# A change to a kernel

A Trainium2 kernel in raw Bass. Each change is traced through the code before it is run; then its result is given, and at the end why.

## The inputs

From the reference program:

~~~python
kernel_name = 'mk_decoder_preln_d1_seqx_r4_0e5453'
~~~

The reference program's inputs, by name, type and shape:

~~~text
x: float32 [8, 512, 256]
ctx_1024: float32 [8, 512, 256]
L0_attn_W_A: float32 [16, 256]
L0_attn_W_V: float32 [256, 256]
L0_attn_W_O: float32 [256, 256]
L0_attn_b_O: float32 [256]
L0_xattn_WK: float32 [256, 256]
L0_xattn_WV: float32 [256, 256]
L0_xattn_WQ: float32 [256, 256]
L0_ffn_router_w: float32 [256, 16]
L0_ffn_wg_r: float32 [16, 256, 64]
L0_ffn_wu_r: float32 [16, 256, 64]
L0_ffn_wd_r: float32 [16, 64, 256]
L0_ffn_wg_s: float32 [2, 256, 128]
L0_ffn_wu_s: float32 [2, 256, 128]
L0_ffn_wd_s: float32 [2, 128, 256]
~~~

## The kernel

This version passes the check below. Parts that the changes do not touch are left out, as marked.

~~~python
from contextlib import ExitStack
import concourse.bass as bass
from concourse import mybir
P = 128
ALU = mybir.AluOpType
ACT = mybir.ActivationFunctionType
AX = mybir.AxisListType
F32 = mybir.dt.float32
F16 = mybir.dt.float16
BF16 = mybir.dt.bfloat16
U32 = mybir.dt.uint32
I32 = mybir.dt.int32
B, S, E = 8, 512, 256
H, D = 16, 16
NE, MR = 16, 64
C = S // P
K2 = E // P
NSH = 2
PAIRS = NE * MR // P
MID = NSH + PAIRS
PAD = P
ZROW = PAD + S
# ... lines 23 to 30 left out
X_MIX = 64.0
X_QK = 1024.0
X_Q = 256.0
# ... lines 34 to 41 stand in the diff
CONTEXT_AT = {5: (4, (0, 1)), 6: (4, (2, 3)), 7: (5, (0, 1)), 8: (5, (2,))}
CONTEXT_BEFORE = {3: (3, (2,)), 4: (3, (3,))}
SAME_PAIR = {5: 2, 6: 4, 7: 6}
# ... lines 45 to 48 left out
    def __init__(self, sem, per_round, before=0):
        self.sem, self.per_round, self.before = sem, per_round, before
    def at(self, n, count):
        return n * self.per_round + (count + self.before)
class Banks:
    def __init__(self, order, banks, ready, taken):
        assert len(order) % 2 == 0
        self.order, self.banks = order, banks
        self.reached = {}
        n = len(order)
        self.ready, self.taken = Signal(ready, n, n), Signal(taken, n, n)
    def bank(self, use):
        return self.banks[self.order.index(use) % 2]
    def is_ready(self, it, use):
        return self.ready.at(it, self.order.index(use) + 1)
    def was_ready(self, it, use):
        return self.ready.at(it, self.order.index(use) + 1 - len(self.order))
    def is_taken(self, it, use):
        return self.taken.at(it, self.order.index(use) + 1)
    def is_free(self, it, use):
        return self.taken.at(it, self.order.index(use) - 1)
    def reach(self, eng, signal, it, use=None):
        key = (id(eng), signal is self.ready)
        at = self.reached.get(key, 0)
# ... lines 73 to 85 left out
def three_passes(pe, out, stationary, moving, start, stop, **kw):
    pe.matmul(out, stationary[0], moving[0], start=start, stop=False, **kw)
    pe.matmul(out, stationary[0], moving[1], start=False, stop=False, **kw)
    return pe.matmul(out, stationary[1], moving[0], start=False, stop=stop, **kw)
def decoder_layer(nc, x, xr, ctxT, wa, wv, wo, bo, wq, wk, wvx, rw, gu_s, wd_s, gu_r, wd_r, out):
    with ExitStack() as ctx:
        def sb(name, shape, dt=F32):
            return ctx.enter_context(nc.sbuf_tensor(name, shape, dt))
        def bank(name, shape=(P, 512), dt=F32):
            return ctx.enter_context(nc.psum_tensor(name, list(shape), dt))
        def sem(name):
            return ctx.enter_context(nc.semaphore(name))
        def sig(name, per_batch, before=0):
            return Signal(sem(name), per_batch, before)
# ... lines 100 to 106 left out
        w_r = sb("w_r", [P, 2, K2, NE], F16)
# ... lines 108 to 130 left out
        val = sb("val", [P, 2, C, E], F16)
        cT_in = sb("cT_in", [P, K2, S])
        cT = sb("cT", [P, 2, K2, S], F16)
        mix = sb("mix", [P, K2, 2, C, P], F16)
        mixT_by_k = sb("mixT", [P, K2, 2, S], F16)
        mixT = mixT_by_k[:].rearrange("p k a s -> p a k s")
        vx = sb("vx", [P, 2, C, E], F16)
        qT = sb("qT", [P, 2, K2, S], F16)
        x_res = sb("x_res", [P, C, E])
        h2 = sb("h2", [P, C, E])
        h2T = sb("h2T", [P, 2, K2, S], F16)
# ... lines 142 to 144 left out
        s_scaled = sb("s_scaled", [P, C])
        s_rsum = sb("s_rsum", [P, C])
        prob = sb("prob", [P, 2, S])
# ... lines 148 to 154 stand in the diff
        top_f = sb("top_f", [P, C, 2])
        l_shift = sb("l_shift", [P, C, NE])
        l_exp = sb("l_exp", [P, C, NE])
# ... lines 158 to 167 left out
        combT = sb("combT", [NE, S])
        gated = sb("gated", [P, SLOTS, S])
        mid = sb("mid", [P, 2, SLOTS, S], F16)
# ... lines 171 to 193 left out
        pieces += [(names.index("gu_r"), slice(k, k + 1), slice(at, at + NR // 2))
                   for k in range(K2) for at in range(0, NR, NR // 2)]
        pieces += [(names.index("wd_r"), slice(at, at + PAIRS // 2), slice(None)) for at in range(0, PAIRS, PAIRS // 2)]
        borrowed = {"gu_s": (x_out, 0), "wd_s": (h3, 0), "wo": (h3, 2), "wvx": (x_res, 0)}
        stage = sb("stage", [P, sum(k * n for name, _, _, k, n in loads if name not in borrowed)])
        staged, at = {}, 0
        for name, _, _, k, n in loads:
            if name in borrowed:
                buffer, c = borrowed[name]
                flat = buffer[:, c:c + k * n // E].rearrange("p c e -> p (c e)")
# ... lines 204 to 207 left out
        comb_rows = stage[:, 0:PAIRS * S].rearrange("p (q s) -> p q s", q=PAIRS)
        cT_ins = 4 * [cT_in[:], mid[:].rearrange("p a j s -> p (a j s)").bitcast(F32)[:, 0:K2 * S]
                  .rearrange("p (k s) -> p k s", k=K2)]
# ... lines 211 to 217 stand in the diff
                          q_v[1].rearrange("p (a c e) -> p a c e", a=2, c=C)))
        pairs += [pairs[2], pairs[4], pairs[4]]
        pairs[4] = (x_out[:].rearrange("p c e -> p (c e)").bitcast(F16).rearrange("p (a k s) -> p a k s", a=2, k=K2),
                    pairs[4][0].rearrange("p a k s -> p (a k s)").rearrange("p (a c e) -> p a c e", a=2, c=C))
        turned = Banks(TURNED, [bank(f"turned{k}") for k in range(2)], sem("turned_ready"), sem("turned_taken"))
        score = Banks(SCORE, [bank(f"score{k}") for k in range(2)], sem("score_ready"), sem("score_taken"))
        rows = Banks(ROWS, [bank(f"rows{k}") for k in range(2)], sem("rows_ready"), sem("rows_taken"))
        wide = bank("wide", [P, 2, 512])
        comb_dram = nc.dram_tensor("comb_scratch", [NE, S], F32, kind="Internal").ap()
        q_dram = nc.dram_tensor("q_scratch", [B, P, 2 * K2 * S], F16, kind="Internal").ap()
        v_dram = nc.dram_tensor("v_scratch", [B, P, 2 * C * E], F16, kind="Internal").ap()
        z_dram = nc.dram_tensor("z_scratch", [B, 2 * H, ZROW], F16, kind="Internal").ap()
# ... lines 230 to 243 left out
        ctx_stored = [sem(f"ctx_stored{n}") for n in range(B)]
# ... lines 245 to 253 left out
        h_ready = [sig(f"h_ready{n}", 1 if n == 1 else 2, 1) for n in range(3)]
# ... lines 255 to 264 left out
        h1T_hi = sig("h1T_hi", 2)
        h1p_hi = sig("h1p_hi", 1)
# ... lines 267 to 273 stand in the diff
        z_hi = sig("z_hi", 1)
        z_split = sig("z_split", 1)
# ... lines 276 to 303 left out
        def hold(eng, signal, value):
            eng.wait_ge(signal.sem, value)
            eng.sem_inc(held[eng.engine], 1)
        def backwards(row):
            return row.rearrange("p (c t) -> p c t", t=P)[:, :, ::-1]
        def parts(t, *index):
            return [t[(slice(None), a, *index)] for a in range(2)]
# ... lines 311 to 322 left out
        def gate_slot(j, late):
            if late and j >= NSH:
                return toep_flat[:, 0:PAIRS * 2 * S].bitcast(F32)[:, (j - NSH) * S:(j - NSH + 1) * S]
            return gated[:, j % SLOTS]
        def mid_slot(j, half, late):
            if late and j >= NSH:
# ... lines 329 to 334 stand in the diff
            return (pairs[n][1][:, half, 2 * (u - K2):2 * (u - K2) + 2].rearrange("p c e -> p (c e)"), X_VX / X_W)
        block = ctx.enter_context(nc.Block())
        @block.sync
        def _(sp):
            def load_x(b, turned_in=None):
                if turned_in is not None:
                    sp.wait_ge(turned.ready.sem, turned.is_ready(turned_in, "h1.1"))
                elif not isinstance(b, int) or b > 0:
                    sp.wait_ge(h1p_split.sem, h1p_split.at(b - 4, 1))
                rows_of = xr[b].rearrange("(c p) e -> p c e", p=P)
                first = isinstance(b, int) and b == 0
                if first:
                    sp.dma_start(x_in[:, 0:2], rows_of[:, 0:2]).then_inc(half_x[0], 16)
                some = slice(2, C) if first else slice(0, C)
                sp.dma_start(x_in[:, some], rows_of[:, some]).then_inc(x_loaded.sem, 16)
            def load_residual(b):
                if not isinstance(b, int) or b > 0:
                    sp.wait_ge(rows.taken.sem, rows.is_taken(b, "o2"))
                sp.dma_start(x_bo[:], x[b].rearrange("(c p) e -> p c e", p=P)).then_inc(xb_loaded.sem, 16)
            def move_mix(b):
                for g in range(K2):
                    hold(sp, mix_split, mix_split.at(b - 1, g + 1))
                    sp.dma_start(mixT_by_k[:, g].rearrange("p a (c s) -> p (a c) s", s=P),
                                 mix[:, g].rearrange("p a c e -> p (a c e)"), transpose=True).then_inc(mixT_moved[g].sem, 16)
            def move_h1(b):
                sp.wait_ge(rows.ready.sem, rows.is_ready(b - 1, "v2"))
# ... lines 361 to 366 stand in the diff
                sp.dma_start(cT_ins[n], ctxT[n].rearrange("(k p) s -> p k s", p=P)).then_inc(c_loaded[n], 16)
            def store_context(n):
                sp.wait_ge(ctx_taken.sem, ctx_taken.at(n, UNITS))
                for dram, buf, inner in ((q_dram, pairs[n][0], "p a k s -> p (a k s)"),
                                         (v_dram, pairs[n][1], "p a c e -> p (a c e)")):
                    sp.dma_start(dram[n], buf.rearrange(inner)).then_inc(ctx_stored[n], 16)
            def fetch_context(it, b):
                if isinstance(b, int):
                    sp.wait_ge(ctx_stored[b], 32)
                sp.wait_ge(turned.ready.sem, turned.is_ready(it, "p3"))
                sp.dma_start(qT[:].rearrange("p a k s -> p (a k s)"), q_dram[b]).then_inc(ctx_loaded.sem, 16)
                sp.dma_start(vx[:].rearrange("p a c e -> p (a c e)"), v_dram[b]).then_inc(ctx_loaded.sem, 16)
            def spread_comb(it, b):
                sp.wait_ge(turned.taken.sem, turned.is_taken(it, "combT"))
                sp.dma_start(comb_dram, combT[:]).then_inc(comb_stored.sem, 16)
# ... lines 382 to 415 left out
            def iteration(it, f, m, d, n, c=None):
# ... lines 417 to 466 left out
                        load_context(c + 1)
                if f and m:
# ... lines 469 to 474 stand in the diff
            iteration(0, True, False, False, True)
            iteration(1, True, True, False, True)
# ... lines 477 to 480 left out
        def _(pool):
# ... lines 482 to 495 left out
            pool.sem_inc(mid_split.sem, MID)
            def reciprocal_deviation(b, n, half=0):
                some = slice(2 * half, 2 * half + 2) if n == 2 else slice(0, C)
                hold(pool, aggr_done[n], aggr_done[n].at(b, half + 1))
                pool.tensor_scalar(var_eps[n][:, some], mean_var[n][:, some, 1], EPS, X_H ** -2, ALU.add,
                                   ALU.mult).then_inc(eps_added[n].sem, 1)
                pool.wait_ge(eps_added[n].sem, eps_added[n].at(b, half + 1))
                pool.tensor_tensor(rstd[n][:, some], var_eps[n][:, some], minus_half[:, some],
                                   ALU.pow).then_inc(rstd_done[n].sem, 1)
            def make_shift(b):
                pool.tensor_scalar(minus_mean[:, 2:C], mean_var[1][:, 2:C, 0], -1.0, None,
                                   ALU.mult).then_inc(mean_turned.sem, 1)
# ... lines 508 to 513 stand in the diff
                                   ALU.subtract).then_inc(mid_split.sem, 1)
            def finish(it, b):
                for j in range(MID):
# ... lines 517 to 523 left out
            def part_context_columns(n):
                for k in range(K2):
                    pool.wait_ge(c_hi.sem, c_hi.at(n, k + 1))
                    pool.tensor_tensor(cTs[n % 2][:, 1, k], cT_ins[n][:, k], cTs[n % 2][:, 0, k],
                                       ALU.subtract).then_inc(c_split.sem, 1)
            def iteration(it, f, m, d, n, c=None):
# ... lines 530 to 539 left out
                    part_context_columns(2)
                    part_context_columns(3)
                if m:
# ... lines 543 to 548 stand in the diff
                        part_context_columns(1)
                    if first and j in (0, 2):
                        part_context_columns(4 + j // 2)
                    if n and j == (4 if d else 5 if m else 1):
                        reciprocal_deviation(it + 1, 0)
                    if m and j == (7 if first else 5):
                        reciprocal_deviation(it - 1, 2)
                    if m and j == (8 if first else 6):
                        reciprocal_deviation(it - 1, 2, 1)
            for half in range(2):
                some = slice(2 * half, 2 * half + 2)
                aggr, eps, rstd_sem = half_x[2:] if not half else (aggr_done[0].sem, eps_added[0].sem, rstd_done[0].sem)
                pool.wait_ge(aggr, 1)
                pool.sem_inc(held[pool.engine], 1)
                pool.tensor_scalar(var_eps[0][:, some], mean_var[0][:, some, 1], EPS, X_H ** -2, ALU.add,
                                   ALU.mult).then_inc(eps, 1)
                pool.wait_ge(eps, 1)
                pool.tensor_tensor(rstd[0][:, some], var_eps[0][:, some], minus_half[:, some],
# ... lines 567 to 569 left out
        def _(act):
            act.sem_inc(y_stored.sem, 16)
            def part_weights(some):
                for i in some:
# ... lines 574 to 576 left out
                    act.activation(dst[:, 0, k, at], staged[name][:, k, at], ACT.Copy, scale=X_W).then_inc(w_hi, 1)
            def part_product():
                for k in range(K2):
                    act.wait_ge(qk_product, k + 1)
                    act.activation(w_qk[:, 0, k], wide[:, k, 0:E], ACT.Copy,
                                   scale=X_QK / (X_W * X_W * 16)).then_inc(qk_hi, 1)
            def part_turned(it, b, dst, hi, use):
                for k in range(K2):
                    act.wait_ge(turned.ready.sem, turned.is_ready(it, f"{use}.{k}"))
                    act.activation(dst[:, 0, k], turned.bank(f"{use}.{k}")[:], ACT.Copy).then_inc(hi.sem, 1)
            def part_h1(b):
                act.wait_ge(h_ready[0].sem, h_ready[0].at(b, 2))
                if not isinstance(b, int) or b > 3:
# ... lines 590 to 595 stand in the diff
                for c in (2, 3):
                    last = act.activation(h2[:, c], x_res[:, c], ACT.Identity, bias=shift[:, c:c + 1],
                                          scale=rstd[1][:, c:c + 1])
                last.then_inc(h2_normed.sem, 1)
            def take_first_mix(g):
                act.wait_ge(mix_ready.sem, mix_ready.at(0, g + 1))
                act.activation(h2[:, :, P * g:P * g + P], wide[:, g].rearrange("p (c e) -> p c e", c=C), ACT.Copy,
                               scale=X_MIX / (X_Z * X_V)).then_inc(mix_taken, 1)
            def take_mix(b, g):
                act.wait_ge(mix_ready.sem, mix_ready.at(b, g + 1))
                act.activation(mix[:, g, 0].rearrange("p c e -> p (c e)"), wide[:, g], ACT.Copy,
                               scale=X_MIX / (X_Z * X_V)).then_inc(mix_hi.sem, 1)
            def part_values(it, b, c):
                act.wait_ge(rows.ready.sem, rows.is_ready(it, f"v{c}"))
                act.activation(val[:, 0, c:c + 2].rearrange("p c e -> p (c e)"), rows.bank(f"v{c}")[:], ACT.Copy,
                               scale=X_V / (X_H * X_W)).then_inc(val_hi.sem, 1)
            def part_context_columns(n):
# ... lines 613 to 615 left out
                for k in range(K2):
                    act.activation(cTs[n % 2][:, 0, k], cT_ins[n][:, k], ACT.Copy).then_inc(c_hi.sem, 1)
            def part_context(n, units):
                if n in SAME_PAIR and 0 in units:
                    act.wait_ge(ctx_stored[SAME_PAIR[n]], 32)
                for u in units:
                    act.wait_ge(ctx_ready.sem, ctx_ready.at(n, u + 1))
                    dst, scale = context_unit(n, u, 0)
                    act.activation(dst, wide[:, u % 2], ACT.Copy, scale=scale).then_inc(ctx_hi.sem, 1)
# ... lines 625 to 629 left out
            def part_prob(it, b, c):
                act.wait_ge(turned.ready.sem, turned.is_ready(it, f"pt{c}"))
# ... lines 632 to 634 left out
            def tanh(it, b, j, late=False):
                if not late or j < NSH:
                    act.wait_ge(mid_split.sem, mid_split.at(b, j + 1 - SLOTS))
                act.wait_ge(score.ready.sem, score.is_ready(it, f"g{j}"))
                act.activation(gate_slot(j, late), score.bank(f"g{j}")[:], ACT.Tanh,
                               scale=0.5 / (X_H * X_W)).then_inc(tanh_done.sem, 1)
            def part_mid(b, j, late=False):
                act.wait_ge(gated_done.sem, gated_done.at(b, j + 1))
                act.activation(mid_slot(j, 0, late), gate_slot(j, late), ACT.Copy).then_inc(mid_hi.sem, 1)
# ... lines 644 to 660 left out
            def part_z(b):
                if not isinstance(b, int) or b > 0:
                    act.wait_ge(z_stored.sem, z_stored.at(b, 0))
                act.wait_ge(score.taken.sem, score.is_taken(b, "z"))
                act.activation(z_parts[:, 0], z_exp[:], ACT.Copy, scale=z_rsum[:]).then_inc(z_hi.sem, 1)
            def keep_x(b):
                act.wait_ge(h_ready[2].sem, h_ready[2].at(b, 2))
                act.wait_ge(y_stored.sem, y_stored.at(b, 0))
                act.activation(x_out[:], x_res[:], ACT.Copy).then_inc(x_kept.sem, 1)
# ... lines 670 to 673 left out
            def iteration(it, f, m, d, n, c=None):
# ... lines 675 to 708 left out
                if c == 6:
                    act.wait_ge(ctx_stored[4], 32)
# ... lines 711 to 732 left out
                if m:
                    part_turned(it, it - 1, h2T, h2T_hi, "h2")
                if first:
                    part_context(3, (1,))
                if m:
# ... lines 738 to 743 stand in the diff
                        tanh(it, it - 2, j)
                    if d and j == MID - 1:
                        part_mid(it - 2, j - 1)
                    if first and j == AHEAD:
                        act.wait_ge(ctx_stored[1], 32)
                    if m and j < C + AHEAD:
                        part_prob(it, it - 1, j - AHEAD)
                        if first and j in CONTEXT_BEFORE:
# ... lines 752 to 757 stand in the diff
                        part_context_columns(4)
                    if first and j in CONTEXT_AT:
                        k, units = CONTEXT_AT[j]
# ... lines 761 to 770 stand in the diff
                    part_mid(it - 2, MID - 1)
                if n and d:
                    z_powers(it + 1)
                elif n:
                    part_turned(it, it + 1, h1T, h1T_hi, "h1")
            part_weights(range(2))
            part_turned(-1, 0, h1T, h1T_hi, "h1")
# ... lines 778 to 786 left out
        def _(dve):
            turned.begin(dve, turned.taken, "h1.0")
            for banks in (score, rows):
                dve.sem_inc(banks.taken.sem, len(banks.order))
            for n in range(3):
                dve.sem_inc(h_ready[n].sem, 1)
            dve.sem_inc(y_taken.sem, 4)
            def part_weights(some):
                for i in some:
# ... lines 796 to 798 left out
                    dve.scalar_tensor_tensor(dst[:, 1, k, at], staged[name][:, k, at], X_W, dst[:, 0, k, at],
                                             ALU.mult, ALU.subtract).then_inc(w_lo, 1)
            def part_product():
                for k in range(K2):
                    dve.wait_ge(qk_hi, k + 1)
                    dve.scalar_tensor_tensor(w_qk[:, 1, k], wide[:, k, 0:E], X_QK / (X_W * X_W * 16), w_qk[:, 0, k],
                                             ALU.mult, ALU.subtract).then_inc(qk_lo, 1)
# ... lines 806 to 809 left out
            def aggregate(b, n, last, half=0):
                last.then_inc(stats_done[n].sem, 1)
                hold(dve, stats_done[n], stats_done[n].at(b, half + 1))
                for c in range(2 * half, 2 * half + 2) if n == 2 else range(C):
# ... lines 814 to 821 stand in the diff
                                             ALU.subtract, ALU.mult)
                    if c % 2:
                        last.then_inc(h_ready[n].sem, 1)
            def part_turned(it, b, dst, hi, use):
                for k in range(K2):
                    turned.take(dve, it, f"{use}.{k}")
                    dve.wait_ge(hi.sem, hi.at(b, k + 1))
                    dve.tensor_tensor(dst[:, 1, k], turned.bank(f"{use}.{k}")[:], dst[:, 0, k],
                                      ALU.subtract).then_inc(turned.taken.sem, 1)
            def part_h1(b):
                dve.wait_ge(h1p_hi.sem, h1p_hi.at(b - 3, 1))
                hi, lo = (h1p[:, a].rearrange("p k c e -> p c k e") for a in range(2))
                dve.tensor_tensor(lo, x_in[:].rearrange("p c (k e) -> p c k e", k=K2), hi,
                                  ALU.subtract).then_inc(h1p_split.sem, 1)
            def part_mix(b, g):
                dve.wait_ge(mix_hi.sem, mix_hi.at(b - 1, g + 1))
                hi, lo = (mix[:, g, a].rearrange("p c e -> p (c e)") for a in range(2))
                dve.scalar_tensor_tensor(lo, wide[:, g], X_MIX / (X_Z * X_V), hi, ALU.mult,
                                         ALU.subtract).then_inc(mix_split.sem, 1)
            def z_max(b):
                score.take(dve, b, "z")
                dve.wait_ge(score.ready.sem, score.is_ready(b, "z"))
                dve.reduce_max(z_nmax[:], score.bank("z")[0:H, :], AX.X, negate=True).then_inc(z_maxed.sem, 1)
# ... lines 845 to 847 left out
            def part_values(it, b, c):
                rows.take(dve, it, f"v{c}")
                dve.wait_ge(val_hi.sem, val_hi.at(b, c // 2 + 1))
                dve.scalar_tensor_tensor(val[:, 1, c:c + 2].rearrange("p c e -> p (c e)"), rows.bank(f"v{c}")[:],
                                         X_V / (X_H * X_W), val[:, 0, c:c + 2].rearrange("p c e -> p (c e)"),
                                         ALU.mult, ALU.subtract).then_inc(rows.taken.sem, 1)
            def part_context(n, units):
                for u in units:
# ... lines 856 to 858 left out
                    dve.scalar_tensor_tensor(lo, wide[:, u % 2], scale, hi, ALU.mult,
                                             ALU.subtract).then_inc(ctx_taken.sem, 1)
            def score_max(it, b, c):
                score.take(dve, it, f"s{c}")
                dve.wait_ge(score.ready.sem, score.is_ready(it, f"s{c}"))
# ... lines 864 to 874 left out
            def part_prob(it, b, c):
# ... lines 876 to 878 left out
                dve.scalar_tensor_tensor(probT[:, 1, c % 2, 0:n], turned.bank(f"pt{c}")[:, 0:n], X_P,
                                         probT[:, 0, c % 2, 0:n], ALU.mult, ALU.subtract).then_inc(turned.taken.sem, 1)
            def attended(it, c):
                turned.take(dve, it, f"p{c}")
                dve.wait_ge(score.taken.sem, score.is_taken(it, f"s{c}"))
                dve.wait_ge(turned.ready.sem, turned.is_ready(it, f"p{c}"))
                dve.scalar_tensor_tensor(x_res[:, c], turned.bank(f"p{c}")[:, 0:E], s_rsum[:, c:c + 1], x_res[:, c],
                                         ALU.mult, ALU.add).then_inc(turned.taken.sem, 1)
            def open_gate(it, b, j, late=False):
# ... lines 888 to 893 left out
                dve.wait_ge(score.taken.sem, score.is_taken(it, f"g{j}"))
# ... lines 895 to 898 left out
            def pass_gate(it, b, j, late=False):
# ... lines 900 to 902 left out
                dve.wait_ge(rows.ready.sem, rows.is_ready(it, f"u{j}"))
# ... lines 904 to 907 left out
                dve.wait_ge(rows.taken.sem, rows.is_taken(it, f"u{j}"))
                dve.sem_inc(gated_done.sem, 1)
            def weigh_gate(it, b, j):
                loaded = comb_loaded[2 * (j - NSH) // PAIRS]
                dve.wait_ge(loaded.sem, loaded.at(b, 32))
                dve.wait_ge(rows.taken.sem, rows.is_taken(it, f"u{j}"))
# ... lines 914 to 941 left out
            def route(it, b):
                rows.take(dve, it, "logit")
                dve.wait_ge(rows.ready.sem, rows.is_ready(it, "logit"))
# ... lines 945 to 954 left out
                dve.tensor_tensor(e2_in[:], top[:, :, 1], top[:, :, 0], ALU.subtract).then_inc(shifted.sem, 1)
                dve.tensor_tensor(l_shift[:], logit[:], top[:, :, 0:1].to_broadcast([P, C, NE]),
                                  ALU.subtract).then_inc(shifted.sem, 1)
# ... lines 958 to 964 left out
            def part_z(b):
                dve.wait_ge(z_hi.sem, z_hi.at(b, 1))
                dve.scalar_tensor_tensor(z_parts[:, 1], z_exp[:], z_rsum[:], z_parts[:, 0], ALU.mult,
                                         ALU.subtract).then_inc(z_split.sem, 1)
# ... lines 969 to 988 left out
            def take_comb(it):
                turned.take(dve, it, "combT")
                dve.wait_ge(turned.ready.sem, turned.is_ready(it, "combT"))
                dve.tensor_copy(combT[:], turned.bank("combT")[0:NE, :]).then_inc(turned.taken.sem, 1)
# ... lines 993 to 998 left out
            def iteration(it, f, m, d, n, c=None):
# ... lines 1000 to 1053 left out
                if m:
                    dve.wait_ge(x_biased.sem, x_biased.at(it - 1, 1))
                    dve.wait_ge(x_kept.sem, x_kept.at(it - 2, 1))
                    for k in range(0, C, 2):
                        rows.take(dve, it, f"o{k}")
                        dve.wait_ge(rows.ready.sem, rows.is_ready(it, f"o{k}"))
# ... lines 1060 to 1133 left out
                            part_h1(it + 1)
                if not d:
                    for banks in (score, rows):
# ... lines 1137 to 1144 stand in the diff
                    score.reach(dve, score.taken, it)
                    z_max(it + 1)
                elif n:
                    part_turned(it, it + 1, h1T, h1T_hi, "h1")
                for banks in (turned, score) if d and not n else (turned,):
                    banks.reach(dve, banks.taken, it)
                if d and not (isinstance(it, int) and it == B):
                    add_y(it - 2)
            for half in range(2):
                loaded, stats_sem, aggr = half_x[0:3] if not half else (x_loaded.sem, stats_done[0].sem, aggr_done[0].sem)
                dve.wait_ge(loaded, 16)
                statistics(0, x_in, range(2 * half, 2 * half + 2)).then_inc(stats_sem, 1)
                dve.wait_ge(stats_sem, 1)
                dve.sem_inc(held[dve.engine], 1)
                for c in range(2 * half, 2 * half + 2):
                    last = dve.bn_aggr(mean_var[0][:, c], stats[0][:, c])
                last.then_inc(aggr, 1)
            for half in range(2):
                dve.wait_ge(rstd_done[0].sem if half else half_x[4], 1)
# ... lines 1164 to 1166 left out
                last.then_inc(h_ready[0].sem, 1)
# ... lines 1168 to 1180 left out
        def _(pe):
            turned.begin(pe, turned.ready, "h1.0")
            for banks in (score, rows):
                pe.sem_inc(banks.ready.sem, len(banks.order))
# ... lines 1185 to 1192 left out
            def turn_halves(it, use, src, made, b, second=None):
                pe.wait_ge(turned.taken.sem, turned.is_free(it, f"{use}.1"))
                turned.fill(pe, it, f"{use}.0")
                turned.reached[(id(pe), True)] = turned.order.index(f"{use}.1") + 1
                for c in range(C):
                    if c % 2 == 0:
                        if second and c:
                            pe.wait_ge(second.sem, second.at(b, 1))
                        else:
                            pe.wait_ge(made.sem, made.at(b, c // 2 + 1))
                    for k in range(K2):
                        last = pe.transpose(turned.bank(f"{use}.{k}")[:, P * c:P * c + P], src[:, c, P * k:P * k + P],
                                            ident[:])
                        if c == C - 1:
                            last.then_inc(turned.ready.sem, 1)
# ... lines 1208 to 1215 left out
            def project_mix(it, first):
                for use in ("o0", "o2"):
                    rows.fill(pe, it, use)
                    for k in range(K2):
                        if use == "o0" and first:
                            pe.wait_ge(turned.taken.sem, turned.is_taken(it, f"mix.{k}"))
# ... lines 1222 to 1229 left out
            def context(n, units):
                if 0 in units:
                    pe.wait_ge(c_split.sem, c_split.at(n, K2))
                for u in units:
                    if ctx_taken.at(n, u - 1) > 0:
                        pe.wait_ge(ctx_taken.sem, ctx_taken.at(n, u - 1))
                    for c in range(2):
                        for k in range(K2):
                            if u < K2:
                                if c:
                                    continue
                                last = three_passes(pe, wide[:, u], parts(w_qk, k, slice(P * u, P * u + P)),
                                                    parts(cTs[n % 2], k, slice(None)), start=(k == 0),
                                                    stop=(k == K2 - 1))
                            else:
                                at = P * (2 * (u - K2) + c)
                                last = three_passes(pe, wide[:, u % 2, E * c:E * c + E],
                                                    parts(cTs[n % 2], k, slice(at, at + P)),
                                                    parts(w_vx, k, slice(None)), start=(k == 0), stop=(k == K2 - 1))
# ... lines 1249 to 1259 stand in the diff
                score.fill(pe, b, "z")
                for k in range(K2):
                    last = three_passes(pe, score.bank("z")[0:H, :], parts(w_a, k, slice(None)),
                                        parts(h1T, k, slice(None)), start=(k == 0), stop=(k == K2 - 1))
                last.then_inc(score.ready.sem, 1)
            def toeplitz(it, b, g):
                first = isinstance(b, int) and b == 0
                if first and g == 0:
                    pe.wait_ge(first_toep_loaded, 32)
                elif first or g == 0:
                    pe.wait_ge(toep_loaded.sem, toep_loaded.at(b, 32))
                if g == 0:
                    pe.wait_ge(rows.taken.sem, rows.is_taken(it - 1, "v2"))
# ... lines 1273 to 1290 left out
            def turn_probs(it, b, c):
                turned.fill(pe, it, f"pt{c}")
                pe.wait_ge(prob_ready.sem, prob_ready.at(b, c + 1))
                for t in range(c + 1):
                    last = pe.transpose(turned.bank(f"pt{c}")[:, P * t:P * t + P], prob[:, c % 2, P * t:P * t + P],
                                        ident[:])
                last.then_inc(turned.ready.sem, 1)
            def attend(it, c):
                turned.fill(pe, it, f"p{c}")
                pe.wait_ge(turned.taken.sem, turned.is_taken(it, f"pt{c}"))
                for t in range(c + 1):
                    last = three_passes(pe, turned.bank(f"p{c}")[:, 0:E], parts(probT, c % 2, slice(P * t, P * t + P)),
                                        parts(vx, t, slice(None)), start=(t == 0), stop=(t == c))
                last.then_inc(turned.ready.sem, 1)
            def gate_up(it, j, late=False, some=slice(None)):
                halves = ((0, score, f"g{j}"), (P, rows, f"u{j}"))
# ... lines 1307 to 1315 stand in the diff
                pe.wait_ge(weighed.sem, weighed.at(it - 2, 8))
                for c in range(C):
                    last = pe.transpose(turned.bank("combT")[0:NE, P * c:P * c + P], comb[:, c], ident[:])
                last.then_inc(turned.ready.sem, 1)
            def down(b, j, late=False):
                pe.wait_ge(mid_split.sem, mid_split.at(b, j + 1))
                halves = [mid_slot(j, a, late) for a in range(2)]
                for c in range(C):
                    last = three_passes(pe, wide[:, c // 2, E * (c % 2):E * (c % 2) + E],
                                        [half[:, P * c:P * c + P] for half in halves], parts(w_d, j, slice(None)),
                                        start=(j == 0 and c % 2 == 0), stop=(j == MID - 1), skip_group_check=True)
                    if j == MID - 1 and c % 2:
                        last.then_inc(y_ready.sem, 1)
            def finish(it, b):
                gate_up(it, 0, late=True)
                gate_up(it, 1, late=True)
# ... lines 1332 to 1347 left out
            def iteration(it, f, m, d, n, c=None):
# ... lines 1349 to 1351 left out
                if f and m and (not d or c == 6):
                    pe.wait_ge(turned.taken.sem, turned.is_taken(it - 1, "h1.1"))
# ... lines 1354 to 1400 left out
                if m:
                    turn_halves(it, "h2", h2, h_ready[1], it - 1, h2_normed)
                if d:
                    gate_up(it, 2, some=slice(1, 2))
# ... lines 1405 to 1408 left out
                if m:
# ... lines 1410 to 1412 left out
                    pe.wait_ge(turned.taken.sem, turned.is_taken(it, "h2.1"))
                    scores(it, 0)
                    scores(it, 1)
# ... lines 1416 to 1426 stand in the diff
                        if at < C:
                            turn_probs(it, it - 1, at)
# ... lines 1429 to 1437 left out
                        context(*CONTEXT_AT[j])
                    if d and m and j <= C:
# ... lines 1440 to 1447 stand in the diff
                    down(it - 2, MID - 3)
                if n and d:
# ... lines 1450 to 1452 left out
                elif n:
                    pe.wait_ge(h_ready[0].sem, h_ready[0].at(it + 1, 2))
                    turn(it, "h1", x_in)
                if d:
                    down(it - 2, MID - 2)
# ... lines 1458 to 1461 left out
                if d:
                    down(it - 2, MID - 1)
# ... lines 1464 to 1476 left out
            pe.wait_ge(turned.taken.sem, turned.is_taken(-1, "h1.1"))
# ... lines 1478 to 1528 left out
~~~

## The check

Each version is built for the chip and then run in the instruction-level simulator with its race detector on. The run must end, and the outputs must be finite and agree with the reference within bounds. A version can fail by a data race, a semaphore race, a deadlock, NaN or inf, wrong values, a read of memory that it has not written, or a refusal by the build. The simulator fills memory that was never written with NaN and refuses most reads of bytes that still belong to an earlier tile.

## Change 1, to the kernel above

~~~diff
--- before.py
+++ after.py
@@ -34,8 +34,8 @@
 X_VX = 16.0
 X_P = 4096.0
 X_MID = 16.0
-TURNED = ["mix.0", "mix.1", "combT", "h2.0", "h2.1", "pt0", "pt1", "p0", "pt2", "p1", "pt3", "p2", "p3", "h3.0", "h3.1",
-          "h1.0", "h1.1", "none"]
+TURNED = ["mix.0", "mix.1", "combT", "h2.0", "h2.1", "pt0", "pt1", "p0", "pt2", "p1", "pt3", "p2", "p3",
+          "none", "h1.0", "h1.1"]
 SCORE = ["z", "g0", "g1", "g2", "s0", "s1", "g3", "s2", "g4", "s3", "g5", "g6", "g7", "g8", "g9", "none"]
 ROWS = ["logit", "v0", "v2", "u0", "o0", "o2", "u1", "u2", "u3", "u4", "u5", "u6", "u7", "u8", "u9", "none"]
 AHEAD = 3
@@ -148,7 +148,7 @@
         probT = sb("probT", [P, 2, 2, S], F16)
         h3 = sb("h3", [P, C, E])
         x_out = sb("x_out", [P, C, E])
-        h3T = sb("h3T", [P, 2, K2, S], F16)
+        h3T = sb("h3T", [P, 2, 2, K2, S // 2], F16)
         logit = sb("logit", [P, C, NE])
         top = sb("top", [P, C, 8])
         top_i = sb("top_i", [P, C, 8], U32)
@@ -211,7 +211,8 @@
         cT_ins[7] = cT_in[:]
         toep_flat = toep[:].rearrange("p a h s -> p (a h s)")
         cTs = [cT[:], w_q_k[:].rearrange("p w a k e -> p (w a k e)").rearrange("p (a k s) -> p a k s", a=2, k=K2)]
-        pairs = [(qT[:], vx[:]), (h3T[:], probT[:].rearrange("p a n (k e) -> p a (n k) e", e=E))]
+        h3T_flat = h3T[:].rearrange("p n a k s -> p (n a k s)")
+        pairs = [(qT[:], vx[:]), (h3T_flat.rearrange("p (a k s) -> p a k s", a=2, k=K2), probT[:].rearrange("p a n (k e) -> p a (n k) e", e=E))]
         for n in range(3):
             q_v = [stage[:, 1024 * (2 * n + i):1024 * (2 * n + i + 1)].bitcast(F16) for i in range(2)]
             pairs.append((q_v[0].rearrange("p (a k s) -> p a k s", a=2, k=K2),
@@ -267,7 +268,9 @@
         h1p_split = sig("h1p_split", 1)
         h1T_moved = sig("h1T_moved", 16)
         h2T_hi = sig("h2T_hi", 2)
-        h3T_hi = sig("h3T_hi", 2)
+        h3_hi = sig("h3_hi", 2)
+        h3_split = sig("h3_split", 2)
+        h3T_moved = [sig(f"h3T_moved{half}", 16) for half in range(2)]
         z_maxed = sig("z_maxed", 2)
         z_exped = sig("z_exped", 1)
         z_summed = sig("z_summed", 1)
@@ -329,6 +332,11 @@
                 at = PAIRS * 2 * S + ((j - NSH) * 2 + half) * S
                 return toep_flat[:, at:at + S]
             return mid[:, half, j % SLOTS]
+        def h3_parts(half):
+            at = 2 * K2 * 2 * P * half
+            return h2[:].rearrange("p c e -> p (c e)").bitcast(F16)[:, at:at + 2 * K2 * 2 * P]
+        def h3_rows(half, a):
+            return h3_parts(half).rearrange("p (a k c e) -> p a c k e", a=2, k=K2, c=2)[:, a]
         def context_unit(n, u, half):
             if u < K2:
                 return pairs[n][0][:, half, u], X_Q / X_QK
@@ -361,6 +369,14 @@
                 hold(sp, h1p_split, h1p_split.at(b - 3, 1))
                 sp.dma_start(h1T[:].rearrange("p a k (c s) -> p (a k c) s", s=P),
                              h1p[:].rearrange("p a k c e -> p (a k c e)"), transpose=True).then_inc(h1T_moved.sem, 16)
+            def move_h3(it, b, half, d):
+                if d:
+                    sp.wait_ge(rows.ready.sem, rows.is_ready(it, f"u{MID - 1}"))
+                else:
+                    sp.wait_ge(ctx_stored[1], 32)
+                hold(sp, h3_split, h3_split.at(b, half + 1))
+                sp.dma_start(h3T[:, half].rearrange("p a k (c s) -> p (a k c) s", s=P), h3_parts(half),
+                             transpose=True).then_inc(h3T_moved[half].sem, 16)
             def load_context(n):
                 if n >= 2:
                     sp.wait_ge(c_split.sem, c_split.at(n - 2 if n < B - 1 else n - 1, K2))
@@ -469,6 +485,9 @@
                     fetch_context(it, it)
                 if n and d:
                     move_h1(it + 1)
+                if m:
+                    for half in range(2):
+                        move_h3(it, it - 1, half, d)
                 if d:
                     sp.wait_ge(y_taken.sem, y_taken.at(it - 2, 2))
                     sp.dma_start(out[it - 2].rearrange("(c p) e -> p c e", p=P), x_out[:]).then_inc(y_stored.sem, 16)
@@ -508,6 +527,10 @@
                 pool.wait_ge(mean_turned.sem, mean_turned.at(b, 1))
                 pool.wait_ge(rstd_done[1].sem, rstd_done[1].at(b, 1))
                 pool.tensor_tensor(shift[:, 2:C], minus_mean[:, 2:C], rstd[1][:, 2:C], ALU.mult).then_inc(shift_made.sem, 1)
+            def part_h3(b, half):
+                pool.wait_ge(h3_hi.sem, h3_hi.at(b, half + 1))
+                pool.tensor_tensor(h3_rows(half, 1), h3[:, 2 * half:2 * half + 2].rearrange("p c (k e) -> p c k e", k=K2),
+                                   h3_rows(half, 0), ALU.subtract).then_inc(h3_split.sem, 1)
             def part_mid(b, j, late=False):
                 pool.wait_ge(mid_hi.sem, mid_hi.at(b, j + 1))
                 pool.tensor_tensor(mid_slot(j, 1, late), gate_slot(j, late), mid_slot(j, 0, late),
@@ -543,6 +566,8 @@
                     reciprocal_deviation(it - 1, 1)
                     make_shift(it - 1)
                 for j in range(MID):
+                    if m and j in (MID - 3, MID - 2):
+                        part_h3(it - 1, j - (MID - 3))
                     if d and j:
                         part_mid(it - 2, j)
                     if f and not m and j == 2:
@@ -590,6 +615,10 @@
                     act.wait_ge(h1T_moved.sem, h1T_moved.at(b - 4, 16))
                 act.activation(h1p[:, 0].rearrange("p k c e -> p c k e"), x_in[:].rearrange("p c (k e) -> p c k e", k=K2),
                                ACT.Copy).then_inc(h1p_hi.sem, 1)
+            def part_h3(b, half):
+                act.wait_ge(h_ready[2].sem, h_ready[2].at(b, half + 1))
+                act.activation(h3_rows(half, 0), h3[:, 2 * half:2 * half + 2].rearrange("p c (k e) -> p c k e", k=K2),
+                               ACT.Copy).then_inc(h3_hi.sem, 1)
             def normalise_last(b, it):
                 act.wait_ge(shift_made.sem, shift_made.at(b, 1))
                 act.wait_ge(turned.ready.sem, turned.was_ready(it, "h2.1"))
@@ -738,6 +767,8 @@
                     exp_scores(it, it - 1, 0)
                     exp_scores(it, it - 1, 1)
                 for j in range(AHEAD, MID):
+                    if m and j == MID - 2:
+                        part_h3(it - 1, 0)
                     if d and j < MID - 1:
                         part_mid(it - 2, j - 1)
                     if d:
@@ -752,6 +783,8 @@
                             part_context(*CONTEXT_BEFORE[j])
                         if j - 1 < C:
                             exp_scores(it, it - 1, j - 1)
+                    if m and j == MID - 2:
+                        part_h3(it - 1, 1)
                     if n and d and j == 6:
                         part_h1(it + 1)
                     if first and j == AHEAD:
@@ -761,10 +794,6 @@
                         part_context(k, units)
                     if first and j == AHEAD + 1:
                         part_context_columns(5)
-                if d and m:
-                    act.wait_ge(rows.ready.sem, rows.is_ready(it, f"u{MID - 1}"))
-                if m:
-                    part_turned(it, it - 1, h3T, h3T_hi, "h3")
                 if first:
                     part_context(5, (3,))
                 if d:
@@ -814,8 +843,10 @@
                     last = dve.bn_aggr(mean_var[n][:, c], stats[n][:, c])
                 last.then_inc(aggr_done[n].sem, 1)
             def normalise(b, it, n, src, dst, half=0):
-                if n and not half:
-                    dve.wait_ge(turned.ready.sem, turned.was_ready(it, f"h{n + 1}.1"))
+                if n == 1:
+                    dve.wait_ge(turned.ready.sem, turned.was_ready(it, "h2.1"))
+                elif n and not half and (not isinstance(b, int) or b > 0):
+                    dve.wait_ge(h3_split.sem, h3_split.at(b, 0))
                 dve.wait_ge(rstd_done[n].sem, rstd_done[n].at(b, half + 1))
                 for c in range(2 * half, 2 * half + 2) if n else range(C):
                     last = dve.tensor_scalar(dst[:, c], src[:, c], mean_var[n][:, c, 0:1], rstd[n][:, c:c + 1],
@@ -1137,8 +1168,6 @@
                         banks.reach(dve, banks.taken, it)
                 else:
                     rows.reach(dve, rows.taken, it)
-                if m:
-                    part_turned(it, it - 1, h3T, h3T_hi, "h3")
                 if first:
                     part_context(5, (3,))
                 if n and d:
@@ -1249,11 +1278,14 @@
                     last.then_inc(ctx_ready.sem, 1)
             def logits(it):
                 rows.fill(pe, it, "logit")
-                pe.wait_ge(turned.taken.sem, turned.is_taken(it - 1, "h3.1"))
                 for q in range(C):
+                    if q % 2 == 0:
+                        moved = h3T_moved[q // 2]
+                        pe.wait_ge(moved.sem, moved.at(it - 2, 16))
                     for k in range(K2):
                         last = three_passes(pe, rows.bank("logit")[:, NE * q:NE * q + NE],
-                                            parts(h3T, k, slice(P * q, P * q + P)), parts(w_r, k, slice(None)),
+                                            [h3T[:, q // 2, a, k, P * (q % 2):P * (q % 2) + P] for a in range(2)],
+                                            parts(w_r, k, slice(None)),
                                             start=(k == 0), stop=(k == K2 - 1))
                 last.then_inc(rows.ready.sem, 1)
             def z_product(b):
@@ -1307,9 +1339,9 @@
                 for at, banks, use in halves[::-1] if j == AHEAD and not late else halves[some]:
                     banks.fill(pe, it, use)
                     for k in range(K2):
-                        last = three_passes(pe, banks.bank(use)[:],
+                        last = three_passes(pe, banks.bank(use)[:].rearrange("p (n s) -> p n s", n=2),
                                             parts(w_gu, k, slice(2 * P * j + at, 2 * P * j + at + P)),
-                                            parts(h3T, k, slice(None)), start=(k == 0), stop=(k == K2 - 1))
+                                            [h3T[:, :, a, k] for a in range(2)], start=(k == 0), stop=(k == K2 - 1))
                     last.then_inc(banks.ready.sem, 1)
             def turn_comb(it):
                 turned.fill(pe, it, "combT")
@@ -1416,11 +1448,7 @@
                 if c == 6:
                     pe.wait_ge(w_lo, len(pieces))
                 for j in range(AHEAD, MID):
-                    if d and m and j == MID - 1:
-                        gate_up(it, j, some=slice(0, 1))
-                        turn_halves(it, "h3", h3, h_ready[2], it - 1)
-                        gate_up(it, j, some=slice(1, 2))
-                    elif d:
+                    if d:
                         gate_up(it, j)
                     if m:
                         at = j - AHEAD
@@ -1440,8 +1468,6 @@
                         down(it - 2, j - 1)
                     if d and (C + 1 if m else AHEAD) < j < MID - 1:
                         down(it - 2, j - 2)
-                if m and not d:
-                    turn_halves(it, "h3", h3, h_ready[2], it - 1)
                 if first:
                     context(5, (3,))
                 if d and m:
~~~

### Trace

**Step 1. The diff, hunk by hunk.**
- Constants: `TURNED` loses "h3.0" and "h3.1" and moves "none". It goes from 18 to 16 uses over the two turned banks.
- `h3T` becomes `[P, 2, 2, K2, S // 2]` F16, ordered half, hi/lo, k, s.
- `pairs[1][0]` becomes a flat view of `h3T`.
- Semaphores: `h3T_hi` goes; `h3_hi`, `h3_split` and two `h3T_moved` come.
- `h3_parts` and `h3_rows` view `h2` as F16 staging.
- SP gains `move_h3`, two transposing DMAs per m iteration, placed before the output store.
- Pool gains `part_h3`, called at the head of the `j` body for `j in (MID - 3, MID - 2)`.
- ACT gains `part_h3` around `j == MID - 2` and loses `part_turned` for h3 with its wait on the last u.
- DVE: `normalise` waits change, and h3 `part_turned` goes.
- PE: `logits` waits on `h3T_moved`, `gate_up` reads the new layout, and the h3 `turn_halves` calls go.

**Step 2. Turned banks.** "none" is at index 13, so "h1.0" is at 14 and "h1.1" at 15, an even total of 16. Before, h1.0 was at index 15 and the pad was last. The parity assert holds. The h1 uses still land in two different banks (14 % 2 = 0, 15 % 2 = 1). `reach`/`fill` bodies are left out, so the bump over "none" cannot be followed. Nothing printed contradicts it.

**Step 3. Sizes and views.** `h2` is 4 × 256 F32 per partition, or 2048 F16 elements. `h3_parts(0)` covers 0 to 1023 and `h3_parts(1)` covers 1024 to 2047, so both fit. `h3_rows` reads the part as `(a k c e)`, and the DMA destination is `p (a k c) s` with a 256-wide half cut into c = 2. Block (a, k, c) of the source lands in block (a, k, c) of `h3T[:, half]`. `logits` reads `h3T[:, q // 2, a, k, P * (q % 2):...]`, the same block for column q. `gate_up` moves `h3T[:, :, a, k]`, [P, 2, 256], into a bank viewed [P, 2, 256]: 512 columns, one bank. The indices agree.

**Step 4. DMA legality.** The Trainium skill's DMA page requires HWDGE, an SBUF destination, a 2-byte dtype and partitions a multiple of 16. SP, F16 and 128 partitions meet these. It also warns of two transposing streams at once. `move_mix`, `move_h1` and `move_h3` are all issued by SP, so the printed transposes form one stream.

**Step 5. Is `h2` free when ACT writes hi into it?** ACT has passed `part_turned(it, it - 1, h2T, ...)`, which waits for h2.0 and h2.1, so the PE reads are over. Pool writes lo after `h3_hi`, and the DMA reads after `h3_split`. The next writer of `h2` is `normalise` with n = 1 in the next iteration, which waits only for h2.1. The `logits` for that iteration waits on both `h3T_moved`. DVE reaches "o0" and "o2" later in `ROWS` order, and their PE work follows the logits on the in-order PE. That orders DVE after the moves.

**Step 6. Is `h3T` free when the DMA writes it?** With d, `move_h3` waits for u9, the last matmul of the last `gate_up`. Without d, it waits for `ctx_stored[1]` at 32, covering the context pair stored from the same bytes. `h3_split` then carries the source order.

**Step 7. Pool's queue at batch 0.** Can the new `part_h3` on Pool be reached with its inputs makeable? `MID = NSH + PAIRS`, with PAIRS = 16 × 64 / 128 = 8, so MID = 10. The calls fall at j = 7 (half 0) and j = 8 (half 1). The loop body begins:

`if m and j in (MID - 3, MID - 2): part_h3(it - 1, j - (MID - 3))`

and later in the same body has:

`if m and j == (7 if first else 5): reciprocal_deviation(it - 1, 2)`

In a steady iteration the deviations are at j = 5 and 6, ahead of `part_h3` at 7 and 8. That order is sound.

With `first`, the deviation for half 0 is at j = 7, after `part_h3` half 0 in the same trip. The definition of `first` is left out, but `7 if first` sits under `if m`. ACT also uses `first` with `part_prob` and `ctx_stored[1]`, work of the iteration `iteration(1, True, True, False, True)`.

**Step 8. The chain at it = 1, b = 0, half 0.**
- Pool at j = 7 runs `pool.wait_ge(h3_hi.sem, h3_hi.at(b, half + 1))`, value 0 × 2 + 1 = 1.
- The only printed increment of `h3_hi` is ACT's `part_h3`, which first waits for `h_ready[2].at(0, 1)` = 0 × 2 + 1 + 1 = 2.
- DVE seeds `h_ready[2]` with 1. The next increment comes from `normalise` with n = 2, half 0.
- That waits for `rstd_done[2].at(0, 1)`, which is 1.
- `rstd_done[2]` is incremented in Pool's `reciprocal_deviation(b, 2, ...)`. The prologue after the Pool loop touches only index 0.
- That call is behind Pool's own wait in program order.

Could another engine supply the count? No printed line outside Pool increments `rstd_done[2]`. Could Pool pass its wait by reordering? The Trainium skill's tensor engine page gives reordering to PE alone, and a wait on an engine's queue holds what follows it. The cycle Pool → ACT → DVE → Pool is closed.

**Step 9. Half 1 and the rest.** At j = 8 the order is the same: `part_h3` half 1 stands before the half 1 deviation when `first`. ACT issues half 0 at the head of j = 8 and half 1 later in the trip, which is harmless alone. DVE's new wait `h3_split.at(b, 0)` is skipped for b = 0 and is 2b after, counting both halves of every earlier batch. SP's `hold` on `h3_split` would also starve.

**Step 10. Weighing.** The views, transposes and steady-state waits close. The first m iteration puts Pool's wait for `h3_hi` ahead of the deviation that must come before it, on every schedule. No output of batch 0 can be stored by then, and no earlier fault was found. The remaining doubt is the unprinted definition of `first`. The forecast is that the run stops in iteration 1 with Pool, ACT and DVE waiting on each other.

Verdict before the run: it deadlocks (chance of passing: 4 in 100).

### Result

The version deadlocked.

~~~text
DeadlockException: Deadlock detected!
simulate(): machine quiescent with 58 timeline(s) still parked — deadlock:
  core 0 I-116: parked on SemWait { wait: SyncWait { sync_type: semaphore, id: 180, ant_name: Some("ctx_taken"), wait_mode: sem_ge_imm, wait_value: Some(24), wait_reg: None }, receive_overhead_ns: 0 }
  core 0 I-1974: parked on SemWait { wait: SyncWait { sync_type: semaphore, id: 163, ant_name: Some("rstd_done2"), wait_mode: sem_ge_imm, wait_value: Some(1), wait_reg: None }, receive_overhead_ns: 7 }
[cut]
~~~

## Trying a fix

Steps 7 and 8 found it. `rstd_done2` parked at 1 is DVE's `normalise` for batch 0; Pool's `part_h3` stands before the deviation that supplies it. The `ctx_taken` wait for 24 is likely `store_context(5)` starving downstream. The message is cut. Step 9's half 1 needs mending too.

~~~diff
--- before.py
+++ after.py
@@ -567,6 +567,4 @@
                     make_shift(it - 1)
                 for j in range(MID):
-                    if m and j in (MID - 3, MID - 2):
-                        part_h3(it - 1, j - (MID - 3))
                     if d and j:
                         part_mid(it - 2, j)
@@ -581,4 +579,7 @@
                     if m and j == (8 if first else 6):
                         reciprocal_deviation(it - 1, 2, 1)
+                    at = MID - 2 if first else MID - 3
+                    if m and j in (at, at + 1):
+                        part_h3(it - 1, j - at)
             for half in range(2):
                 some = slice(2 * half, 2 * half + 2)
~~~

With `first`, Pool now issues both deviations, at j = 7 and 8, before either `part_h3`, at the ends of trips 8 and 9. Steady trips keep 7 and 8, after `part_mid`, which waits on nothing from `h3_split`. All counts stay. The remaining risk is ACT's `part_h3` at j = 8: if DVE's left-out order puts `normalise` behind work that needs later ACT instructions, a second cycle shows. A race on `h2` is also possible. Passing is somewhat likelier than not. Chance of passing: 66 in 100.

The patched version passed the check.

The run confirms that the wait cycle on Pool is gone and that ACT's `part_h3` at j = 8 closes none; nothing was run on a chip. The patch cures the fault. It gives up the early place: in iteration 1 each half goes a trip later, and in steady trips `part_h3` now follows `part_mid`, which the fault did not need. Whether half 0 could stay in trip 7 is untested; `store_context(5)` remains a guess.

## Why change 1 failed

The rule comes from the code: a wait must not precede, on its own in-order queue, an instruction that its signal depends on. In the passing kernel Pool had no wait on the h3 split, which ran on ACT and DVE, so no such wait stood before the deviations in Pool's queue. The cycle lies in the program's own waits, so a chip would hang too (not run).

The trace in hindsight. The forecast was right, and by the real cause. One slip is in step 5, "which waits only for h2.1": `normalise` with n = 1 also waits for `rstd_done[1]`, and ACT's `normalise_last` writes part of `h2` as well; the conclusion is untouched. The counts recompute: `TURNED` 18 to 16, MID 10, `h_ready[2]` target 2, half parts of 1024 elements. The definition of `first` was a left-out line; the result bears out that iteration 1 takes the late order. Step 2's doubt about `reach` and `fill` is not met by the message, and the patched version passes with the same `TURNED`.

To carry over. When a new blocking call is added to an engine's per-trip schedule, compare its place with that of every call on the same engine that its signal depends on, also through other engines: first the trip and, where the trip is the same as for half 0 here, the order inside the body. Do so separately for each special iteration such as `7 if first else 5`.
